# A change to a kernel

A Trainium2 kernel in raw Bass. Each change is traced through the code before it is run; then its result is given, and at the end why.

## The inputs

The reference program's inputs, by name, type and shape:

~~~text
x: float32 [8, 128, 128]
ctx_1024: float32 [8, 120, 128]
mask_BxSxS2_bf0: bool [8, 128, 120]
L0_attn_ln_g: float32 [128]
L0_attn_ln_b: float32 [128]
L0_attn_w_qkvb: float32 [128, 512]
L0_attn_b_qkvb: float32 [512]
L0_attn_w_out: float32 [128, 128]
L0_attn_b_out: float32 [128]
L0_xattn_Wq: float32 [128, 1024]
L0_xattn_Wk: float32 [128, 1024]
L0_xattn_Wv: float32 [128, 1024]
L0_xattn_Wr: float32 [128, 1024]
L0_xattn_ub_w: float32 [64]
L0_xattn_vb_w: float32 [64]
L0_xattn_head_w: float32 [128, 16]
L0_xattn_Wo: float32 [1024, 128]
L0_xattn_ln_g: float32 [128]
L0_xattn_ln_b: float32 [128]
L0_ffn_Wg: float32 [128, 8]
L0_ffn_W1: float32 [8, 128, 176]
L0_ffn_W2: float32 [8, 128, 176]
L0_ffn_W3: float32 [8, 176, 128]
L0_ffn_Ws1: float32 [128, 352]
L0_ffn_Ws2: float32 [128, 352]
L0_ffn_Ws3: float32 [352, 128]
~~~

## The kernel

This version passes the check below. Parts that the changes do not touch are left out, as marked.

~~~python
import concourse.bass as bass
from concourse import mybir
from contextlib import ExitStack
B, T, C = 8, 128, 128
NH, DH = 16, 8
CH = 32
NC = T // CH
J = 120
XH, DK = 16, 64
PAIRS = XH // 2
GB = 4
NG = B // GB
GT = GB * T
EXP, HID = 8, 176
REST = HID - 128
SHID = 352
HCH = EXP + EXP // 2 + 3
BANK = 512
LN_EPS = 1e-5
NORM_EPS = 1e-6
SCALE = float(C) ** -0.5
NEG = -2.0 ** 60
def layer(nc, x, ctxT, mask, w_qkvb, w_out, cols, rows, consts, Wq, Wk, Wv, WrT, Wo, head_w, rot_tab,
# ... lines 24 to 27 left out
    ALU = mybir.AluOpType
    ACT = mybir.ActivationFunctionType
    AX = mybir.AxisListType.X
    ctx = ExitStack()
    with ctx:
        def sb(name, shape, dt=fp32):
            return ctx.enter_context(nc.sbuf_tensor(name, shape, dt))
        def sem(name):
            return ctx.enter_context(nc.semaphore(name))
        hk = sb("hk", [128, PAIRS, B, J])
        hv = sb("hv", [J, B, XH * DK])
# ... lines 39 to 45 left out
        ident = sb("ident", [128, 128])
        same_head = sb("same_head", [128, 128])
# ... lines 48 to 54 left out
        small = sb("small", [128, 16])
        relb = sb("relb", [128, XH])
        st = sb("st", [128, B, 6])
        mv = sb("mv", [128, B, 2])
        rs = sb("rs", [128, B])
        var = sb("var", [128, B])
        neg_half = sb("neg_half", [128, B])
        nmax = sb("nmax", [128, XH * B])
        rsum = sb("rsum", [128, XH * B])
        gate = sb("gate", [128, B, XH])
        rden = sb("rden", [128, 2, GB])
        rt = sb("rt", [128, 12, GB, EXP])
        pw = sb("pw", [128, B, EXP])
        REGION = 26624
        region = sb("region", [128, REGION])
        at = [0]
        def cut(*shape, p=128):
            n = 1
            for s in shape:
                n *= s
            assert at[0] + n <= REGION, at[0] + n
            a = region[0:p, at[0]:at[0] + n]
            at[0] += n
            names = "abcd"[:len(shape)]
            if len(shape) == 1:
                return a
            return a.rearrange(f"p ({' '.join(names)}) -> p {' '.join(names)}",
                               **dict(zip(names, shape)))
        kx = cut(2, CH, B, DH + 1)
        mx = cut(2, CH, B, DH + 1)
        qx = cut(2, CH, B, DH)
        hist = cut(CH, B, DH + 1)
# ... lines 87 to 90 left out
        vT = cut(B * T)
        beta = cut(B * T)
        sel = cut(DH, 128)
        wqkvb_s = cut(4 * C)
        wout_s = cut(C)
        Wk_s = cut(XH * DK)
        Wv_s = cut(XH * DK)
        ctxT_s = cut(B, J)
        sq = z.rearrange("p b t -> p (b t)")
        attT = sq
        kk = xn.rearrange("p b t -> p (b t)")
        gT = kk
        at[0] = 0
        hqu = cut(4, GT)
        wsw = cut(2, GT)
        wrot = cut(4, GT)
# ... lines 107 to 115 left out
        fT = sb("fT", [128, B * T])
        terms = sb("terms", [128, 2, B, 2 * DH + 2])
        upd = sb("upd", [128, 2, B])
        ps = ctx.enter_context(nc.psum_tensor("ps", [128, 8, BANK], fp32))
        ld = {n: sem("ld_" + n) for n in
              ["x0", "x1", "cols", "rows", "ident", "same", "sel", "wqkvb", "wout", "ctx", "Wk", "Wv", "Wq",
               "Wr", "Wo", "tail", "mask", "moe"]}
# ... lines 123 to 126 left out
        zT_ps = sem("zT_ps")
        nT_ready = sem("nT_ready")
        k_ps = sem("k_ps")
        kT_ready = sem("kT_ready")
        sq_ready = sem("sq_ready")
        norm_ps = sem("norm_ps")
        norm_ready = sem("norm_ready")
        small_ready = sem("small_ready")
        beta_ps = sem("beta_ps")
        beta_ready = sem("beta_ready")
        v_ps = sem("v_ps")
        v_ready = sem("v_ready")
        q_ps = sem("q_ps")
# ... lines 140 to 143 left out
        values_ready = sem("values_ready")
        spread_ps = sem("spread_ps")
        spread_ev = sem("spread_ev")
        kx_ready = sem("kx_ready")
        scan_step = sem("scan_step")
        scan_done = sem("scan_done")
        att_ps = sem("att_ps")
        att_ev = sem("att_ev")
        ctxp_ps = sem("ctxp_ps")
        ctxp_ev = sem("ctxp_ev")
# ... lines 154 to 192 left out
        down_used = sem("down_used")
        stored = sem("stored")
        vec = sem("vec")
        pool_own = sem("pool_own")
        CTX_UNITS = [("k", g, p) for g in range(NG) for p in range(PAIRS)] + \
                    [("v", b, h) for b in range(B) for h in range(2)]
        CTX_SPLIT = 16
        NU = NG * XH
        NP = NU // 2
        TURNED, SCORES, SCALED, TURN, VALUES, LAST = 1, 2, 3, 4, 5, 6
        STEPS = NU + LAST
        HALF = XH - 1 + LAST
        POST_AT = {HALF + 1: (0, 1), HALF + 2: (2,), HALF + 3: (3, 4), HALF + 4: (5, 6), HALF + 5: (7, 8),
                   HALF + 6: (9,), HALF + 7: (10,)}
        Z3_AT = HALF + 8
        ROUTE_AT = Z3_AT + 1
        UP_FROM = max(NU, Z3_AT + 1)
        UP_EARLY = STEPS - UP_FROM
        S_BANK, W_BANK, HQ_BANK, PT_BANK, O_BANK, Y_BANK, MISC = 0, 2, 3, 4, 5, 6, 7
        def up_bank(u):
            return 2 if u < 3 or u % 2 == 0 else 0
        def expert(m, e):
            return 2 * e + m - 1
        block = ctx.enter_context(nc.Block())
        @block.sync
        def _(sp):
            for h in range(2):
                sp.dma_start(xs[:, h * GB:(h + 1) * GB, :],
                             x[h * GB:(h + 1) * GB, :, :].rearrange("b t c -> t b c")).then_inc(ld[f"x{h}"], 16)
            sp.dma_start(ident[:, :], consts[:, 0:128]).then_inc(ld["ident"], 16)
            sp.dma_start(wqkvb_s, w_qkvb).then_inc(ld["wqkvb"], 16)
            sp.dma_start(same_head[:, :], consts[:, 128:256]).then_inc(ld["same"], 16)
            sp.dma_start(sel.rearrange("p a b -> p (a b)"), consts[:, 256:256 + DH * 128]).then_inc(ld["sel"], 16)
            sp.dma_start(rows_s[:, :, :].rearrange("p a c -> p (a c)"),
                         rows.rearrange("a c -> (a c)").partition_broadcast(128)).then_inc(ld["rows"], 16)
            sp.dma_start(WrT_s[:, :, :], WrT).then_inc(ld["Wr"], 16)
            sp.dma_start(ctxT_s, ctxT).then_inc(ld["ctx"], 16)
            sp.dma_start(Wk_s, Wk).then_inc(ld["Wk"], 16)
            sp.dma_start(Wv_s, Wv).then_inc(ld["Wv"], 16)
            sp.dma_start(wout_s, w_out).then_inc(ld["wout"], 16)
            sp.dma_start(mask_s[:, :, :], mask).then_inc(ld["mask"], 16)
            sp.dma_start(Wq_s[:, :], Wq).then_inc(ld["Wq"], 16)
            sp.dma_start(turn_s[:, :], rot_tab).then_inc(ld["tail"], 16)
            sp.dma_start(hw_s[:, :], head_w).then_inc(ld["tail"], 16)
            sp.dma_start(Wg_s[:, :], Wg).then_inc(ld["tail"], 16)
            sp.dma_start(Wo_s[:, :, :], Wo).then_inc(ld["Wo"], 16)
            sp.wait_ge(x2_ps, NG)
            sp.dma_start(W1_s, W1).then_inc(ld["moe"], 16)
            sp.dma_start(W2_s, W2).then_inc(ld["moe"], 16)
            sp.dma_start(W3_s, W3).then_inc(ld["moe"], 16)
            for b in range(B):
                sp.wait_ge(down_used, 3 * (b + 1))
                sp.dma_start(out[b, :, :], y3[:, b, :]).then_inc(stored, 16)
            sp.wait_ge(stored, 16 * B)
        @block.gpsimd
        def _(pool):
            nc.gpsimd.memset(neg_half[:, :], -0.5).then_inc(pool_own, 1)
            pool.wait_ge(pool_own, 1)
            def inverse_roots(i, g):
                pool.wait_ge(var_ready, i + 1)
                nc.gpsimd.tensor_tensor(rs[:, g * GB:(g + 1) * GB], var[:, g * GB:(g + 1) * GB],
                                        neg_half[:, 0:GB], ALU.pow).then_inc(rs_ready, 1)
            for i in range(4):
                inverse_roots(i, i % 2)
            pool.wait_ge(xn_ready, B)
            nc.gpsimd.tensor_tensor(xs[:, :, :], xs[:, :, :], xn, ALU.add).then_inc(pool_own, 1)
            pool.wait_ge(pool_own, 2)
            pool.wait_ge(z_ready, B)
            pool.wait_ge(kT_ready, 2)
            kv = kT.rearrange("p (b t) -> p b t", b=B)
            kkv = kk.rearrange("p (b t) -> p b t", b=B)
            nc.gpsimd.memset(kkv[:, :, T - 1:T], 0.0).then_inc(kk_ready, 1)
            nc.gpsimd.tensor_tensor(kkv[:, :, 0:T - 1], kv[:, :, 0:T - 1], kv[:, :, 1:T],
                                    ALU.mult).then_inc(kk_ready, 1)
            pool.wait_ge(ld["rows"], 16)
            nc.gpsimd.tensor_tensor(xs[:, :, :], xs[:, :, :],
                                    rows_s[:, 0:1, :].to_broadcast([128, B, C]), ALU.add).then_inc(base_ready, 1)
            pool.wait_ge(ld["mask"], 16)
            nc.gpsimd.tensor_scalar(maskadd[:, :, :], mask_s[:, :, :], NEG, None, ALU.mult).then_inc(mask_ready, 1)
            for i in range(4, 6):
                inverse_roots(i, i % 2)
            for k in range(NU):
                pool.wait_ge(w_sines, k + 1)
                pool.wait_ge(w_cosines, k + 1)
                nc.gpsimd.tensor_tensor(wrot[:, k % 4, :], wrot[:, k % 4, :], wsw[:, k % 2, :],
                                        ALU.add).then_inc(w_ready, 1)
                for stage in POST_AT.get(k, ()):
                    if stage in (2, 9):
                        inverse_roots(6 + stage // 9, 0)
            for i in range(8, 10):
                inverse_roots(i, 1)
        @block.scalar
        def _(act):
            act.dma_start(cols_s[:, :], cols).then_inc(ld["cols"], 16)
            act.wait_ge(ld["cols"], 16)
            for h in range(2):
                act.wait_ge(zT_ps, h + 1)
                nc.scalar.activation(nT[:, h * GT:(h + 1) * GT], ps[:, h, :], ACT.Identity,
                                     scale=cols_s[:, 0:1], bias=cols_s[:, 1:2]).then_inc(nT_ready, 1)
            for h in range(2):
                act.wait_ge(k_ps, h + 1)
                nc.scalar.activation(sq[:, h * GT:(h + 1) * GT], ps[:, 2 + h, :], ACT.Square,
                                     bias=cols_s[:, 3:4]).then_inc(sq_ready, 1)
                nc.scalar.activation(kT[:, h * GT:(h + 1) * GT], ps[:, 2 + h, :], ACT.Identity,
                                     bias=cols_s[:, 3:4]).then_inc(kT_ready, 1)
            for h in range(2):
                act.wait_ge(norm_ps, h + 1)
                nc.scalar.activation(sq[:, h * GT:(h + 1) * GT], ps[:, 4 + h, :], ACT.Sqrt).then_inc(norm_ready, 1)
            def spread_out(dst, c, u):
                act.wait_ge(spread_ps, 4 * c + u + 1)
                for s in range(2):
                    j = 4 * (u % 2) + 2 * s
                    ins = nc.scalar.activation(
                        dst[:, c % 2, :, :, j:j + 2].rearrange("p t b j -> p j b t"),
                        ps[:, 2 * (u % 2) + s, :].rearrange("p (j b t) -> p j b t", j=2, b=B), ACT.Copy)
                return ins.then_inc(spread_ev, 1)
            def last_column(dst, src, c):
                return nc.scalar.activation(dst[:, c % 2, :, :, DH].rearrange("p t b -> p b t"),
                                            src.rearrange("p (b t) -> p b t", b=B)[:, :, c * CH:(c + 1) * CH],
                                            ACT.Copy)
            def chunk_out(c):
                if c >= 2:
                    act.wait_ge(scan_done, c - 1)
                spread_out(kx, c, 0)
                spread_out(kx, c, 1)
                last_column(kx, gT, c)
                last_column(mx, vT, c).then_inc(kx_ready, 1)
                if c >= 2:
                    act.wait_ge(att_ps, c - 1)
                spread_out(qx, c, 2)
                spread_out(qx, c, 3)
            def ctx_out(i):
                kind, a, h = CTX_UNITS[i]
                act.wait_ge(ctxp_ps, i + 1)
                if kind == "k":
                    nc.scalar.activation(hk[:, h, a * GB:(a + 1) * GB, :],
                                         ps[:, 4 + i % 3, 0:GB * J].rearrange("p (b j) -> p b j", b=GB),
                                         ACT.Copy).then_inc(ctxp_ev, 1)
                else:
                    nc.scalar.activation(hv[:, a, h * BANK:(h + 1) * BANK], ps[0:J, 4 + i % 3, :],
                                         ACT.Copy).then_inc(ctxp_ev, 1)
            def att_out(c):
                act.wait_ge(att_ps, c + 1)
                nc.scalar.activation(attT.rearrange("p (b t) -> p b t", b=B)[:, :, c * CH:(c + 1) * CH],
                                     ps[:, 7, (c % 2) * 256:(c % 2) * 256 + 256]
                                     .rearrange("p (b t) -> p b t", b=B), ACT.Copy).then_inc(att_ev, 1)
            spread_out(kx, 0, 0)
            act.wait_ge(small_ready, 1)
            for h in range(2):
                act.wait_ge(beta_ps, h + 1)
                nc.scalar.activation(beta[:, h * GT:(h + 1) * GT], ps[:, 6 + h, :], ACT.Tanh,
                                     bias=small[:, 0:1], scale=0.5).then_inc(beta_ready, 1)
            spread_out(kx, 0, 1)
            for h in range(2):
# ... lines 347 to 350 left out
            last_column(kx, gT, 0)
            act.wait_ge(values_ready, 1)
            last_column(mx, vT, 0).then_inc(kx_ready, 1)
            for h in range(2):
                act.wait_ge(q_ps, h + 1)
                nc.scalar.activation(qT[:, h * GT:(h + 1) * GT], ps[:, 6 + h, :], ACT.Identity,
                                     bias=cols_s[:, 2:3]).then_inc(q_ready, 1)
            spread_out(qx, 0, 2)
            spread_out(qx, 0, 3)
            act.wait_ge(relb_ps, 1)
            for r in range(2):
                nc.scalar.activation(relb[:, r:XH:2], ps[:, 6 + r, r:XH:2], ACT.Copy).then_inc(relb_ready, 1)
            chunk_out(1)
            for i in range(CTX_SPLIT):
                ctx_out(i)
            att_out(0)
            chunk_out(2)
            for i in range(CTX_SPLIT, len(CTX_UNITS)):
                ctx_out(i)
            att_out(1)
            chunk_out(3)
            att_out(2)
            att_out(3)
            def queries_out(g):
                act.wait_ge(qnT_ps, g + 1)
                nc.scalar.activation(qT[:, g * GT:(g + 1) * GT], ps[:, MISC if g else W_BANK, :],
                                     ACT.Copy).then_inc(qT_ready, 1)
            def hq_out(pair):
                act.wait_ge(hq_ps, pair + 1)
                if pair >= 4:
                    act.wait_ge(s_ps, 2 * (pair - 4) + 2)
                nc.scalar.activation(hqu[:, pair % 4, :], ps[:, HQ_BANK, :], ACT.Identity,
                                     scale=SCALE, bias=small[:, 1:2]).then_inc(hq_ev, 1)
# ... lines 384 to 401 left out
            def outputs_out(pair):
                act.wait_ge(o_ps, 2 * pair + 2)
                if pair >= 2:
                    act.wait_ge(y_ps, pair - 1)
                nc.scalar.activation(oT[:, pair % 2, :, :], ps[:, O_BANK, :].rearrange("p (b i) -> p b i", b=GB),
                                     ACT.Copy).then_inc(oT_ready, 1)
            def z3_out(g):
                act.wait_ge(z3T_ps, g + 1)
                nc.scalar.activation(qT[:, g * GT:(g + 1) * GT], ps[:, MISC, :], ACT.Copy).then_inc(z3T_ready, 1)
            def gate_act(g, i):
                u = g * HCH + i
                act.wait_ge(up_ps, u + 1)
                if u >= 4:
                    act.wait_ge(hid_ready, u - 3)
                nc.scalar.activation(gact[:, u % 4, :], ps[:, up_bank(u), :], ACT.Silu).then_inc(act_ready, 1)
            def route_exponentials(g):
                act.wait_ge(route_sub, g + 1)
                nc.scalar.activation(rt[:, 2, :, :], rt[:, 1, :, :], ACT.Exp).then_inc(route_exp, 1)
            nc.scalar.activation(ident_b[:, :], ident[:, :], ACT.Copy).then_inc(identb_ready, 1)
            queries_out(0)
            hq_out(0)
# ... lines 423 to 450 left out
        def _(dve):
            count = [0]
            norms = [0]
            def own(ins):
                ins.then_inc(vec, 1)
                count[0] += 1
            def settle():
                dve.wait_ge(vec, count[0])
            def stats(src, b0, b1):
                for b in range(b0, b1):
                    own(nc.vector.bn_stats(st[:, b, :], src[:, b, :]))
            def aggregate(b0, b1):
                settle()
                for b in range(b0, b1):
                    own(nc.vector.bn_aggr(mv[:, b, :], st[:, b, :]))
            def variance(b0, b1):
                settle()
                nc.vector.tensor_scalar(var[:, b0:b1], mv[:, b0:b1, 1], LN_EPS, None, ALU.add).then_inc(var_ready, 1)
                norms[0] += 1
            def normalise(dst, src, b0, b1, n, ready=None):
                dve.wait_ge(rs_ready, n)
                for b in range(b0, b1):
                    ins = nc.vector.tensor_scalar(dst[:, b, :], src[:, b, :], mv[:, b, 0:1], rs[:, b:b + 1],
                                                  ALU.subtract, ALU.mult)
                    if ready is None:
                        own(ins)
                    else:
                        ins.then_inc(ready, 1)
# ... lines 479 to 491 left out
            for h in range(2):
                normalise(xn, xs, h * GB, (h + 1) * GB, h + 1, xn_ready)
                dve.wait_ge(xn_ready, (h + 1) * GB)
                stats(xn, h * GB, (h + 1) * GB)
                aggregate(h * GB, (h + 1) * GB)
                variance(h * GB, (h + 1) * GB)
            nc.vector.tensor_scalar(small[:, 3:4], small[:, 2:3], SCALE, None, ALU.mult).then_inc(small_ready, 1)
            for h in range(2):
                normalise(z, xn, h * GB, (h + 1) * GB, h + 3, z_ready)
            dve.wait_ge(norm_ready, 2)
            own(nc.vector.tensor_scalar(sq, sq, NORM_EPS, None, ALU.max))
            settle()
            own(nc.vector.reciprocal(sq, sq))
            dve.wait_ge(beta_ready, 2)
            own(nc.vector.tensor_scalar(beta, beta, 0.5, 0.5, ALU.mult, ALU.add))
            settle()
            own(nc.vector.tensor_tensor(beta, beta, sq, ALU.mult))
            settle()
            own(nc.vector.scalar_tensor_tensor(fT[:, :], beta, -1.0, sq, ALU.mult, ALU.mult))
            settle()
            fv = fT[:, :].rearrange("p (b t) -> p b t", b=B)
            gv = gT.rearrange("p (b t) -> p b t", b=B)
            dve.wait_ge(kk_ps, 2)
            own(nc.vector.memset(gv[:, :, T - 1:T], 0.0))
            for h in range(2):
                nc.vector.tensor_tensor(gv[:, h * GB:(h + 1) * GB, 0:T - 1],
                                        ps[:, 4 + h, :].rearrange("p (b t) -> p b t", b=GB)[:, :, 0:T - 1],
                                        fv[:, h * GB:(h + 1) * GB, 1:T], ALU.mult).then_inc(share_ready, 1)
            dve.wait_ge(v_ready, 2)
            settle()
            nc.vector.tensor_tensor(vT, vT, beta, ALU.mult).then_inc(values_ready, 1)
            def reads(c):
                dve.wait_ge(kx_ready, c + 1)
                ft = fT[:, :].rearrange("p (b t) -> p t b", b=B)[:, c * CH:(c + 1) * CH, :]
                own(nc.vector.tensor_tensor(mx[:, c % 2, :, :, 0:DH], kx[:, c % 2, :, :, 0:DH],
                                            ft.unsqueeze(3).to_broadcast([128, CH, B, DH]), ALU.mult))
                settle()
            def read_state(t, prev):
                return nc.vector.tensor_tensor(terms[:, (t - 1) % 2, :, DH + 1:], hist[:, prev % CH, :, :],
                                               mx[:, (t // CH) % 2, t % CH, :, :], ALU.mult)
            def update(t):
                return nc.vector.tensor_reduce(upd[:, t % 2, :], terms[:, (t - 1) % 2, :, DH:], AX, ALU.add)
            reads(0)
            own(read_state(0, -1))
            settle()
            update(0).then_inc(scan_step, 1)
            for t in range(T):
                c, s = t // CH, t % CH
                done = 1 + 4 * t
                if s == CH - 1 and t < T - 1:
                    reads(c + 1)
                dve.wait_ge(scan_step, done)
                nc.vector.tensor_tensor(terms[:, t % 2, :, 0:DH + 1], kx[:, c % 2, s, :, :],
                                        upd[:, t % 2, :].unsqueeze(2).to_broadcast([128, B, DH + 1]),
                                        ALU.mult).then_inc(scan_step, 1)
                if t < T - 1:
                    read_state(t + 1, t - 1).then_inc(scan_step, 1)
                dve.wait_ge(scan_step, done + 1)
                nc.vector.tensor_tensor(hist[:, t % CH, :, 0:DH], hist[:, (t - 1) % CH, :, 0:DH],
                                        terms[:, t % 2, :, 0:DH], ALU.add).then_inc(scan_step, 1)
                if t < T - 1:
                    dve.wait_ge(scan_step, done + 2)
                    update(t + 1).then_inc(scan_step, 1)
                if s == CH - 1:
                    dve.wait_ge(scan_step, done + (3 if t < T - 1 else 2))
                    dve.wait_ge(spread_ev, 4 * c + 4)
                    nc.vector.tensor_tensor(qx[:, c % 2, :, :, :], hist[:, :, :, 0:DH], qx[:, c % 2, :, :, :],
                                            ALU.mult).then_inc(scan_done, 1)
            dve.wait_ge(base_ready, 1)
            for g in range(NG):
                b0, b1 = g * GB, (g + 1) * GB
                dve.wait_ge(x2_ps, g + 1)
                own(nc.vector.tensor_tensor(xs[:, b0:b1, :], xs[:, b0:b1, :],
                                            ps[:, g, :].rearrange("p (b c) -> p b c", b=GB), ALU.add))
# ... lines 566 to 571 left out
            def maximum(k):
                dve.wait_ge(s_ps, k + 1)
                nc.vector.tensor_reduce(nmax[:, GB * k:GB * k + GB],
                                        ps[:, S_BANK + k % 2, 0:GB * J].rearrange("p (b j) -> p b j", b=GB),
                                        AX, ALU.max, negate=True).then_inc(max_ready, 1)
            def denominators(k):
                dve.wait_ge(p_ready, k + 1)
                own(nc.vector.reciprocal(rden[:, k % 2, :], rsum[:, GB * k:GB * k + GB]))
            def gate_over_denominator(k):
                g, n = k // XH, k % XH
                settle()
                own(nc.vector.tensor_tensor(rden[:, k % 2, :], rden[:, k % 2, :],
                                            gate[:, g * GB:(g + 1) * GB, n], ALU.mult))
            def scale_rows(k):
                settle()
                nc.vector.tensor_tensor(pbuf[:, k % 4, :, :], pbuf[:, k % 4, :, :],
                                        rden[:, k % 2, :].unsqueeze(2).to_broadcast([128, GB, J]),
                                        ALU.mult).then_inc(p_scaled, 1)
            def table(i):
                return turn_s[:, i * T:(i + 1) * T].unsqueeze(1).to_broadcast([128, GB, T])
            def sines(k):
                n = k % XH
                dve.wait_ge(w_swapped, k + 1)
                if k >= 4:
                    dve.wait_ge(s_ps, k - 3)
                nc.vector.scalar_tensor_tensor(wrot[:, k % 4, :].rearrange("p (b i) -> p b i", b=GB),
                                               ps[:, W_BANK, :].rearrange("p (b i) -> p b i", b=GB),
                                               relb[:, n:n + 1], table(0), ALU.add, ALU.mult).then_inc(w_sines, 1)
            def cosines(k):
                v = wsw[:, k % 2, :].rearrange("p (b i) -> p b i", b=GB)
                nc.vector.tensor_tensor(v, v, table(1), ALU.mult).then_inc(w_cosines, 1)
            def turned_out(k):
                dve.wait_ge(pT_ps, k + 1)
                if k >= 4:
                    dve.wait_ge(o_ps, k - 3)
                nc.vector.tensor_copy(pT[:, k % 4, :, :], ps[0:J, PT_BANK, :].rearrange("p (b i) -> p b i", b=GB)
                                      ).then_inc(pT_ready, 1)
# ... lines 609 to 639 left out
            POST = 11
            def logits(g):
                dve.wait_ge(route_ps, g + 1)
                nc.vector.tensor_copy(rt[:, 0, :, :], ps[:, MISC, 0:GB * EXP].rearrange("p (b e) -> p b e", b=GB)
                                      ).then_inc(logits_ready, 1)
# ... lines 645 to 684 left out
            ROUTE = 13
            def hidden(g, i):
                u = g * HCH + i
                dve.wait_ge(act_ready, u + 1)
                if i == 0 and g:
                    dve.wait_ge(down_ps, g * GB * 3)
                nc.vector.tensor_tensor(hid[:, i, :], gact[:, u % 4, :], ps[:, up_bank(u) + 1, :],
                                        ALU.mult).then_inc(hid_ready, 1)
            def experts_sum(b):
                for m in range(3):
                    u = b * 3 + m
                    bank = 4 + u % 3
                    dve.wait_ge(down_ps, u + 1)
                    if m == 0:
                        nc.vector.tensor_tensor(y3[:, b, :], ps[:, bank, 0:C], xs[:, b, :],
                                                ALU.add).then_inc(down_used, 1)
                        continue
                    if m == 1:
                        dve.wait_ge(down_used, u)
                    for e in range(4):
                        ex = expert(m, e)
                        if e or m == 2:
                            settle()
                            dve.wait_ge(down_used, u)
                        ins = nc.vector.scalar_tensor_tensor(
                            y3[:, b, :], ps[:, bank, e * C:(e + 1) * C], pw[:, b, ex:ex + 1],
                            y3[:, b, :], ALU.mult, ALU.add)
                        if e == 3:
                            ins.then_inc(down_used, 1)
                        else:
                            own(ins)
            def attended(g):
                b0, b1 = g * GB, (g + 1) * GB
                dve.wait_ge(y_ps, (g + 1) * PAIRS)
                nc.vector.tensor_tensor(qn[:, b0:b1, :], qn[:, b0:b1, :],
                                        ps[:, Y_BANK, :].rearrange("p (b c) -> p b c", b=GB),
                                        ALU.add).then_inc(y_ready, 1)
            dve.wait_ge(ld["tail"], 48)
            dve.wait_ge(relb_ready, 2)
# ... lines 724 to 767 left out
                if i < ROUTE:
                    route(1, i)
            for b in range(GB, B):
                experts_sum(b)
        @block.tensor
        def _(pe):
            pe.wait_ge(ld["ident"], 16)
            for b in range(B):
                pe.wait_ge(z_ready, b + 1)
                ins = nc.tensor.transpose(ps[:, b // GB, (b % GB) * T:(b % GB + 1) * T], z[:, b, :], ident[:, :])
                if b % GB == GB - 1:
                    ins.then_inc(zT_ps, 1)
            pe.wait_ge(ld["wqkvb"], 16)
            def project(m, bank, done):
                for h in range(2):
                    pe.wait_ge(nT_ready, h + 1)
                    nc.tensor.matmul(ps[:, bank + h, :], wqkvb_s[:, m * C:(m + 1) * C], nT[:, h * GT:(h + 1) * GT],
                                     start=True, stop=True).then_inc(done, 1)
            def spread(c, u):
                src = kT if u < 2 else qT[:, :]
                for j in range(4):
                    ins = nc.tensor.matmul(
                        ps[:, 2 * (u % 2) + j // 2, (j % 2) * 256:(j % 2) * 256 + 256],
                        sel[:, 4 * (u % 2) + j, :],
                        src.rearrange("p (b t) -> p b t", b=B)[:, :, c * CH:(c + 1) * CH],
                        start=True, stop=True)
                ins.then_inc(spread_ps, 1)
            def spread_chunk(c):
                for u in range(4):
                    pe.wait_ge(spread_ev, 4 * c + u - 1)
                    spread(c, u)
            def head_sums(src, ready, bank, done):
                for h in range(2):
                    pe.wait_ge(ready, h + 1)
                    nc.tensor.matmul(ps[:, bank + h, :], same_head[:, :], src[:, h * GT:(h + 1) * GT],
                                     start=True, stop=True).then_inc(done, 1)
            project(1, 2, k_ps)
            pe.wait_ge(ld["same"], 16)
            head_sums(sq, sq_ready, 4, norm_ps)
            project(3, 6, beta_ps)
            pe.wait_ge(ld["sel"], 16)
            pe.wait_ge(kT_ready, 2)
            spread(0, 0)
            spread(0, 1)
            pe.wait_ge(norm_ready, 2)
            pe.wait_ge(kk_ready, 2)
            head_sums(kk, kk_ready, 4, kk_ps)
            pe.wait_ge(spread_ev, 1)
            project(2, 0, v_ps)
            pe.wait_ge(beta_ready, 2)
            project(0, 6, q_ps)
            pe.wait_ge(v_ready, 2)
            pe.wait_ge(q_ready, 2)
            spread(0, 2)
            pe.wait_ge(spread_ev, 2)
            spread(0, 3)
            def ctx_project(i):
                kind, a, h = CTX_UNITS[i]
                if i >= 3:
                    pe.wait_ge(ctxp_ev, i - 2)
                if kind == "k":
                    nc.tensor.matmul(ps[:, 4 + i % 3, 0:GB * J], Wk_s[:, h * 128:(h + 1) * 128],
                                     ctxT_s[:, a * GB:(a + 1) * GB, :],
                                     start=True, stop=True).then_inc(ctxp_ps, 1)
                else:
                    nc.tensor.matmul(ps[0:J, 4 + i % 3, :], ctxT_s[:, a, :], Wv_s[:, h * BANK:(h + 1) * BANK],
                                     start=True, stop=True).then_inc(ctxp_ps, 1)
            def attend(c):
                pe.wait_ge(scan_done, c + 1)
                if c >= 1:
                    pe.wait_ge(att_ev, c)
                for j in range(DH):
                    ins = nc.tensor.matmul(ps[:, 7, (c % 2) * 256:(c % 2) * 256 + 256], wout_s,
                                           qx[:, c % 2, :, :, j].rearrange("p t b -> p b t"),
                                           start=(j == 0), stop=(j == DH - 1))
                ins.then_inc(att_ps, 1)
            pe.wait_ge(ld["Wr"], 16)
            pe.wait_ge(small_ready, 1)
            for n in range(XH):
                r = 64 * (n % 2)
                ins = nc.tensor.matmul(ps[:, 6 + n % 2, n:n + 1], WrT_s[r:r + 64, n // 2, :], small[r:r + 64, 3:4],
                                       start=True, stop=True)
            ins.then_inc(relb_ps, 1)
            spread_chunk(1)
            pe.wait_ge(ld["ctx"], 16)
            pe.wait_ge(ld["Wk"], 16)
            pe.wait_ge(ld["Wv"], 16)
            pe.wait_ge(ld["wout"], 16)
            pe.wait_ge(relb_ready, 2)
            pe.wait_ge(share_ready, 2)
            for i in range(CTX_SPLIT):
                ctx_project(i)
            attend(0)
            spread_chunk(2)
            for i in range(CTX_SPLIT, len(CTX_UNITS)):
                ctx_project(i)
            attend(1)
            spread_chunk(3)
            attend(2)
            attend(3)
            pe.wait_ge(att_ev, 4)
            pe.wait_ge(spread_ev, 4 * NC)
            for b in range(B):
                ins = nc.tensor.transpose(ps[:, b // GB, (b % GB) * C:(b % GB + 1) * C],
                                          attT[:, b * T:(b + 1) * T], ident[:, :])
                if b % GB == GB - 1:
                    ins.then_inc(x2_ps, 1)
            def queries(g):
                for bl in range(GB):
                    pe.wait_ge(qn_ready, g * GB + bl + 1)
                    ins = nc.tensor.transpose(ps[:, MISC if g else W_BANK, bl * T:(bl + 1) * T],
                                              qn[:, g * GB + bl, :], ident[:, :])
                ins.then_inc(qnT_ps, 1)
            def hq_project(pair):
                g, p = pair // PAIRS, pair % PAIRS
                if pair:
                    pe.wait_ge(hq_ev, pair)
                nc.tensor.matmul(ps[:, HQ_BANK, :], Wq_s[:, p * 128:(p + 1) * 128],
                                 qT[:, g * GT:(g + 1) * GT], start=True, stop=True).then_inc(hq_ps, 1)
            def relative(k):
                n, r = k % XH, 64 * (k % 2)
                pe.wait_ge(hq_ev, k // 2 + 1)
                if k:
                    pe.wait_ge(w_swapped, k)
                    pe.wait_ge(w_sines, k)
                nc.tensor.matmul(ps[:, W_BANK, :], WrT_s[r:r + 64, n // 2, :], hqu[r:r + 64, (k // 2) % 4, :],
                                 start=True, stop=True).then_inc(w_ps, 1)
            def scores(k):
                g, n, r = k // XH, k % XH, 64 * (k % 2)
# ... lines 897 to 938 left out
            def gates():
                for b in range(B):
                    ins = nc.tensor.matmul(ps[:, MISC, b * XH:(b + 1) * XH], qT[:, b * T:(b + 1) * T], hw_s[:, :],
                                           start=True, stop=True)
                ins.then_inc(gate_ps, 1)
            def turn_z3(g):
                for bl in range(GB):
                    pe.wait_ge(z3_ready, g * GB + bl + 1)
                    ins = nc.tensor.transpose(ps[:, MISC, bl * T:(bl + 1) * T], qn[:, g * GB + bl, :], ident[:, :])
                ins.then_inc(z3T_ps, 1)
            def route(g):
                pe.wait_ge(z3T_ready, g + 1)
                for bl in range(GB):
                    b = g * GB + bl
                    ins = nc.tensor.matmul(ps[:, MISC, bl * EXP:(bl + 1) * EXP], qT[:, b * T:(b + 1) * T], Wg_s[:, :],
                                           start=True, stop=True)
                ins.then_inc(route_ps, 1)
# ... lines 956 to 1040 left out
    def heads(w):
        return np.ascontiguousarray(w.reshape(C, DK, XH).transpose(0, 2, 1).reshape(C, XH * DK))
    def by_pair(w):
        return np.ascontiguousarray(w.reshape(DK, PAIRS, 2, C).transpose(2, 0, 1, 3).reshape(128, PAIRS, C))
# ... lines 1045 to 1051 left out
    ident = (p[:, None] == p[None, :]).astype(np.float32)
# ... lines 1053 to 1090 left out
def kernel(**inputs):
# ... lines 1092 to 1098 left out
    for name, a in laid.items():
        a = np.ascontiguousarray(a)
        arrays[f"in_{name}"] = a
        args.append(nc.dram_tensor(f"in_{name}", a.shape, mb.dt.from_np(a.dtype), kind="ExternalInput").ap())
    args.append(nc.dram_tensor("out", (B, T, C), mb.dt.float32, kind="ExternalOutput").ap())
# ... lines 1104 to 1107 left out
~~~

## The check

Each version is built for the chip and then run in the instruction-level simulator with its race detector on. The run must end, and the outputs must be finite and agree with the reference within bounds. A version can fail by a data race, a semaphore race, a deadlock, NaN or inf, wrong values, a read of memory that it has not written, or a refusal by the build. The simulator fills memory that was never written with NaN and refuses most reads of bytes that still belong to an earlier tile.

## Change 1, to the kernel above

~~~diff
--- before.py
+++ after.py
@@ -58,7 +58,8 @@
         mv = sb("mv", [128, B, 2])
         rs = sb("rs", [128, B])
         var = sb("var", [128, B])
-        neg_half = sb("neg_half", [128, B])
+        neg_half = sb("neg_half", [128, B * NH])
+        inv = sb("inv", [128, B * NH])
         nmax = sb("nmax", [128, XH * B])
         rsum = sb("rsum", [128, XH * B])
         gate = sb("gate", [128, B, XH])
@@ -97,6 +98,7 @@
         Wv_s = cut(XH * DK)
         ctxT_s = cut(B, J)
         sq = z.rearrange("p b t -> p (b t)")
+        inv_x = vT
         attT = sq
         kk = xn.rearrange("p b t -> p (b t)")
         gT = kk
@@ -130,7 +132,11 @@
         kT_ready = sem("kT_ready")
         sq_ready = sem("sq_ready")
         norm_ps = sem("norm_ps")
-        norm_ready = sem("norm_ready")
+        norm_max = sem("norm_max")
+        inv_ready = sem("inv_ready")
+        inv_spread = sem("inv_spread")
+        inv_ps = sem("inv_ps")
+        inv_used = sem("inv_used")
         small_ready = sem("small_ready")
         beta_ps = sem("beta_ps")
         beta_ready = sem("beta_ready")
@@ -196,7 +202,10 @@
         pool_own = sem("pool_own")
         CTX_UNITS = [("k", g, p) for g in range(NG) for p in range(PAIRS)] + \
                     [("v", b, h) for b in range(B) for h in range(2)]
-        CTX_SPLIT = 16
+        CTX_PARTS = (6, 16, 23, len(CTX_UNITS))
+        SCAN_OPS = 5
+        CTX_LATE = T - 20
+        TAIL = 8
         NU = NG * XH
         NP = NU // 2
         TURNED, SCORES, SCALED, TURN, VALUES, LAST = 1, 2, 3, 4, 5, 6
@@ -219,6 +228,8 @@
             for h in range(2):
                 sp.dma_start(xs[:, h * GB:(h + 1) * GB, :],
                              x[h * GB:(h + 1) * GB, :, :].rearrange("b t c -> t b c")).then_inc(ld[f"x{h}"], 16)
+            sp.dma_start(ctxT_s, ctxT).then_inc(ld["ctx"], 16)
+            sp.dma_start(Wk_s, Wk).then_inc(ld["Wk"], 16)
             sp.dma_start(ident[:, :], consts[:, 0:128]).then_inc(ld["ident"], 16)
             sp.dma_start(wqkvb_s, w_qkvb).then_inc(ld["wqkvb"], 16)
             sp.dma_start(same_head[:, :], consts[:, 128:256]).then_inc(ld["same"], 16)
@@ -226,8 +237,6 @@
             sp.dma_start(rows_s[:, :, :].rearrange("p a c -> p (a c)"),
                          rows.rearrange("a c -> (a c)").partition_broadcast(128)).then_inc(ld["rows"], 16)
             sp.dma_start(WrT_s[:, :, :], WrT).then_inc(ld["Wr"], 16)
-            sp.dma_start(ctxT_s, ctxT).then_inc(ld["ctx"], 16)
-            sp.dma_start(Wk_s, Wk).then_inc(ld["Wk"], 16)
             sp.dma_start(Wv_s, Wv).then_inc(ld["Wv"], 16)
             sp.dma_start(wout_s, w_out).then_inc(ld["wout"], 16)
             sp.dma_start(mask_s[:, :, :], mask).then_inc(ld["mask"], 16)
@@ -256,6 +265,8 @@
                 inverse_roots(i, i % 2)
             pool.wait_ge(xn_ready, B)
             nc.gpsimd.tensor_tensor(xs[:, :, :], xs[:, :, :], xn, ALU.add).then_inc(pool_own, 1)
+            pool.wait_ge(norm_max, 1)
+            nc.gpsimd.tensor_tensor(inv[:, :], inv[:, :], neg_half[:, :], ALU.pow).then_inc(inv_ready, 1)
             pool.wait_ge(pool_own, 2)
             pool.wait_ge(z_ready, B)
             pool.wait_ge(kT_ready, 2)
@@ -284,6 +295,20 @@
         @block.scalar
         def _(act):
             act.dma_start(cols_s[:, :], cols).then_inc(ld["cols"], 16)
+            def ctx_out(i):
+                kind, a, h = CTX_UNITS[i]
+                act.wait_ge(ctxp_ps, i + 1)
+                if kind == "k":
+                    nc.scalar.activation(hk[:, h, a * GB:(a + 1) * GB, :],
+                                         ps[:, 4 + i % 3, 0:GB * J].rearrange("p (b j) -> p b j", b=GB),
+                                         ACT.Copy).then_inc(ctxp_ev, 1)
+                else:
+                    nc.scalar.activation(hv[:, a, h * BANK:(h + 1) * BANK], ps[0:J, 4 + i % 3, :],
+                                         ACT.Copy).then_inc(ctxp_ev, 1)
+            def ctx_part_out(part):
+                for i in range(CTX_PARTS[part - 1] if part else 0, CTX_PARTS[part]):
+                    ctx_out(i)
+            ctx_part_out(0)
             act.wait_ge(ld["cols"], 16)
             for h in range(2):
                 act.wait_ge(zT_ps, h + 1)
@@ -295,9 +320,6 @@
                                      bias=cols_s[:, 3:4]).then_inc(sq_ready, 1)
                 nc.scalar.activation(kT[:, h * GT:(h + 1) * GT], ps[:, 2 + h, :], ACT.Identity,
                                      bias=cols_s[:, 3:4]).then_inc(kT_ready, 1)
-            for h in range(2):
-                act.wait_ge(norm_ps, h + 1)
-                nc.scalar.activation(sq[:, h * GT:(h + 1) * GT], ps[:, 4 + h, :], ACT.Sqrt).then_inc(norm_ready, 1)
             def spread_out(dst, c, u):
                 act.wait_ge(spread_ps, 4 * c + u + 1)
                 for s in range(2):
@@ -321,16 +343,6 @@
                     act.wait_ge(att_ps, c - 1)
                 spread_out(qx, c, 2)
                 spread_out(qx, c, 3)
-            def ctx_out(i):
-                kind, a, h = CTX_UNITS[i]
-                act.wait_ge(ctxp_ps, i + 1)
-                if kind == "k":
-                    nc.scalar.activation(hk[:, h, a * GB:(a + 1) * GB, :],
-                                         ps[:, 4 + i % 3, 0:GB * J].rearrange("p (b j) -> p b j", b=GB),
-                                         ACT.Copy).then_inc(ctxp_ev, 1)
-                else:
-                    nc.scalar.activation(hv[:, a, h * BANK:(h + 1) * BANK], ps[0:J, 4 + i % 3, :],
-                                         ACT.Copy).then_inc(ctxp_ev, 1)
             def att_out(c):
                 act.wait_ge(att_ps, c + 1)
                 nc.scalar.activation(attT.rearrange("p (b t) -> p b t", b=B)[:, :, c * CH:(c + 1) * CH],
@@ -361,15 +373,14 @@
             for r in range(2):
                 nc.scalar.activation(relb[:, r:XH:2], ps[:, 6 + r, r:XH:2], ACT.Copy).then_inc(relb_ready, 1)
             chunk_out(1)
-            for i in range(CTX_SPLIT):
-                ctx_out(i)
+            ctx_part_out(1)
             att_out(0)
             chunk_out(2)
-            for i in range(CTX_SPLIT, len(CTX_UNITS)):
-                ctx_out(i)
+            ctx_part_out(2)
             att_out(1)
             chunk_out(3)
             att_out(2)
+            ctx_part_out(3)
             att_out(3)
             def queries_out(g):
                 act.wait_ge(qnT_ps, g + 1)
@@ -498,17 +509,20 @@
             nc.vector.tensor_scalar(small[:, 3:4], small[:, 2:3], SCALE, None, ALU.mult).then_inc(small_ready, 1)
             for h in range(2):
                 normalise(z, xn, h * GB, (h + 1) * GB, h + 3, z_ready)
-            dve.wait_ge(norm_ready, 2)
-            own(nc.vector.tensor_scalar(sq, sq, NORM_EPS, None, ALU.max))
+            dve.wait_ge(norm_ps, 1)
+            nc.vector.tensor_scalar(inv[:, :], ps[:, 4, 0:B * NH], NORM_EPS ** 2, None, ALU.max).then_inc(norm_max, 1)
+            dve.wait_ge(inv_ready, 1)
+            for h in range(2):
+                nc.vector.tensor_copy(inv_x[:, h * GT:(h + 1) * GT].rearrange("p (n j) -> p n j", j=DH),
+                                      inv[:, h * GB * NH:(h + 1) * GB * NH].unsqueeze(2)
+                                      .to_broadcast([128, GB * NH, DH])).then_inc(inv_spread, 1)
+            dve.wait_ge(beta_ready, 2)
+            dve.wait_ge(inv_ps, 1)
+            r = ps[:, 6:8, :].rearrange("p a n -> p (a n)")
+            own(nc.vector.scalar_tensor_tensor(beta, beta, 1.0, r, ALU.add, ALU.mult))
             settle()
-            own(nc.vector.reciprocal(sq, sq))
-            dve.wait_ge(beta_ready, 2)
-            own(nc.vector.tensor_scalar(beta, beta, 0.5, 0.5, ALU.mult, ALU.add))
-            settle()
-            own(nc.vector.tensor_tensor(beta, beta, sq, ALU.mult))
-            settle()
-            own(nc.vector.scalar_tensor_tensor(fT[:, :], beta, -1.0, sq, ALU.mult, ALU.mult))
-            settle()
+            nc.vector.scalar_tensor_tensor(fT[:, :], beta, -0.5, r, ALU.mult, ALU.mult).then_inc(inv_used, 1)
+            dve.wait_ge(inv_used, 1)
             fv = fT[:, :].rearrange("p (b t) -> p b t", b=B)
             gv = gT.rearrange("p (b t) -> p b t", b=B)
             dve.wait_ge(kk_ps, 2)
@@ -519,44 +533,56 @@
                                         fv[:, h * GB:(h + 1) * GB, 1:T], ALU.mult).then_inc(share_ready, 1)
             dve.wait_ge(v_ready, 2)
             settle()
-            nc.vector.tensor_tensor(vT, vT, beta, ALU.mult).then_inc(values_ready, 1)
-            def reads(c):
+            nc.vector.scalar_tensor_tensor(vT, beta, 0.5, vT, ALU.mult, ALU.mult).then_inc(values_ready, 1)
+            def reads(t):
+                c, s = t // CH, t % CH
                 dve.wait_ge(kx_ready, c + 1)
-                ft = fT[:, :].rearrange("p (b t) -> p t b", b=B)[:, c * CH:(c + 1) * CH, :]
-                own(nc.vector.tensor_tensor(mx[:, c % 2, :, :, 0:DH], kx[:, c % 2, :, :, 0:DH],
-                                            ft.unsqueeze(3).to_broadcast([128, CH, B, DH]), ALU.mult))
-                settle()
+                ft = fT[:, :].rearrange("p (b t) -> p t b", b=B)[:, t, :]
+                return nc.vector.tensor_tensor(mx[:, c % 2, s, :, 0:DH], kx[:, c % 2, s, :, 0:DH],
+                                               ft.unsqueeze(2).to_broadcast([128, B, DH]), ALU.mult)
             def read_state(t, prev):
                 return nc.vector.tensor_tensor(terms[:, (t - 1) % 2, :, DH + 1:], hist[:, prev % CH, :, :],
                                                mx[:, (t // CH) % 2, t % CH, :, :], ALU.mult)
             def update(t):
                 return nc.vector.tensor_reduce(upd[:, t % 2, :], terms[:, (t - 1) % 2, :, DH:], AX, ALU.add)
-            reads(0)
+            def attend(c, s0, s1):
+                nc.vector.tensor_tensor(qx[:, c % 2, s0:s1, :, :], hist[:, s0:s1, :, 0:DH], qx[:, c % 2, s0:s1, :, :],
+                                        ALU.mult).then_inc(scan_done, 1)
+            own(reads(0))
+            own(reads(1))
+            settle()
             own(read_state(0, -1))
             settle()
             update(0).then_inc(scan_step, 1)
             for t in range(T):
                 c, s = t // CH, t % CH
-                done = 1 + 4 * t
-                if s == CH - 1 and t < T - 1:
-                    reads(c + 1)
+                done = SCAN_OPS * t + 1
+                if t + 2 < T:
+                    reads(t + 2).then_inc(scan_step, 1)
                 dve.wait_ge(scan_step, done)
+                n = done + (1 if t + 2 < T else 0)
                 nc.vector.tensor_tensor(terms[:, t % 2, :, 0:DH + 1], kx[:, c % 2, s, :, :],
                                         upd[:, t % 2, :].unsqueeze(2).to_broadcast([128, B, DH + 1]),
                                         ALU.mult).then_inc(scan_step, 1)
                 if t < T - 1:
                     read_state(t + 1, t - 1).then_inc(scan_step, 1)
-                dve.wait_ge(scan_step, done + 1)
+                dve.wait_ge(scan_step, n + 1)
                 nc.vector.tensor_tensor(hist[:, t % CH, :, 0:DH], hist[:, (t - 1) % CH, :, 0:DH],
                                         terms[:, t % 2, :, 0:DH], ALU.add).then_inc(scan_step, 1)
                 if t < T - 1:
-                    dve.wait_ge(scan_step, done + 2)
+                    dve.wait_ge(scan_step, n + 2)
                     update(t + 1).then_inc(scan_step, 1)
-                if s == CH - 1:
-                    dve.wait_ge(scan_step, done + (3 if t < T - 1 else 2))
+                if t == T - 1 - TAIL:
+                    dve.wait_ge(scan_step, n + 3)
                     dve.wait_ge(spread_ev, 4 * c + 4)
-                    nc.vector.tensor_tensor(qx[:, c % 2, :, :, :], hist[:, :, :, 0:DH], qx[:, c % 2, :, :, :],
-                                            ALU.mult).then_inc(scan_done, 1)
+                    attend(c, 0, CH - TAIL)
+                elif t == T - 1:
+                    dve.wait_ge(scan_step, n + 2)
+                    attend(c, CH - TAIL, CH)
+                elif s == CH - 1:
+                    dve.wait_ge(scan_step, n + 3)
+                    dve.wait_ge(spread_ev, 4 * c + 4)
+                    attend(c, 0, CH)
             dve.wait_ge(base_ready, 1)
             for g in range(NG):
                 b0, b1 = g * GB, (g + 1) * GB
@@ -771,6 +797,23 @@
                 experts_sum(b)
         @block.tensor
         def _(pe):
+            def ctx_project(i):
+                kind, a, h = CTX_UNITS[i]
+                if i >= 3:
+                    pe.wait_ge(ctxp_ev, i - 2)
+                if kind == "k":
+                    nc.tensor.matmul(ps[:, 4 + i % 3, 0:GB * J], Wk_s[:, h * 128:(h + 1) * 128],
+                                     ctxT_s[:, a * GB:(a + 1) * GB, :],
+                                     start=True, stop=True).then_inc(ctxp_ps, 1)
+                else:
+                    nc.tensor.matmul(ps[0:J, 4 + i % 3, :], ctxT_s[:, a, :], Wv_s[:, h * BANK:(h + 1) * BANK],
+                                     start=True, stop=True).then_inc(ctxp_ps, 1)
+            def ctx_part(part):
+                for i in range(CTX_PARTS[part - 1] if part else 0, CTX_PARTS[part]):
+                    ctx_project(i)
+            pe.wait_ge(ld["ctx"], 16)
+            pe.wait_ge(ld["Wk"], 16)
+            ctx_part(0)
             pe.wait_ge(ld["ident"], 16)
             for b in range(B):
                 pe.wait_ge(z_ready, b + 1)
@@ -803,43 +846,49 @@
                                      start=True, stop=True).then_inc(done, 1)
             project(1, 2, k_ps)
             pe.wait_ge(ld["same"], 16)
-            head_sums(sq, sq_ready, 4, norm_ps)
+            pe.wait_ge(ctxp_ev, CTX_PARTS[0])
+            pe.wait_ge(sq_ready, 2)
+            for b in range(B):
+                ins = nc.tensor.matmul(ps[:, 4, b * NH:(b + 1) * NH], sq[:, b * T:(b + 1) * T],
+                                       same_head[:, :].rearrange("p (h j) -> p h j", j=DH)[:, :, 0],
+                                       start=True, stop=True)
+            ins.then_inc(norm_ps, 1)
             project(3, 6, beta_ps)
             pe.wait_ge(ld["sel"], 16)
             pe.wait_ge(kT_ready, 2)
             spread(0, 0)
             spread(0, 1)
-            pe.wait_ge(norm_ready, 2)
+            pe.wait_ge(beta_ready, 2)
+            for b in range(B):
+                pe.wait_ge(inv_spread, b // GB + 1)
+                ins = nc.tensor.matmul(ps[:, 6 + b // GB, (b % GB) * T:(b % GB + 1) * T],
+                                       inv_x[:, b * C:(b + 1) * C],
+                                       ident[:, :], start=True, stop=True)
+            ins.then_inc(inv_ps, 1)
+            pe.wait_ge(norm_max, 1)
             pe.wait_ge(kk_ready, 2)
             head_sums(kk, kk_ready, 4, kk_ps)
             pe.wait_ge(spread_ev, 1)
             project(2, 0, v_ps)
-            pe.wait_ge(beta_ready, 2)
+            pe.wait_ge(inv_used, 1)
             project(0, 6, q_ps)
             pe.wait_ge(v_ready, 2)
             pe.wait_ge(q_ready, 2)
             spread(0, 2)
             pe.wait_ge(spread_ev, 2)
             spread(0, 3)
-            def ctx_project(i):
-                kind, a, h = CTX_UNITS[i]
-                if i >= 3:
-                    pe.wait_ge(ctxp_ev, i - 2)
-                if kind == "k":
-                    nc.tensor.matmul(ps[:, 4 + i % 3, 0:GB * J], Wk_s[:, h * 128:(h + 1) * 128],
-                                     ctxT_s[:, a * GB:(a + 1) * GB, :],
-                                     start=True, stop=True).then_inc(ctxp_ps, 1)
-                else:
-                    nc.tensor.matmul(ps[0:J, 4 + i % 3, :], ctxT_s[:, a, :], Wv_s[:, h * BANK:(h + 1) * BANK],
-                                     start=True, stop=True).then_inc(ctxp_ps, 1)
             def attend(c):
-                pe.wait_ge(scan_done, c + 1)
+                cuts = (0, CH) if c < NC - 1 else (0, CH - TAIL, CH)
                 if c >= 1:
                     pe.wait_ge(att_ev, c)
-                for j in range(DH):
-                    ins = nc.tensor.matmul(ps[:, 7, (c % 2) * 256:(c % 2) * 256 + 256], wout_s,
-                                           qx[:, c % 2, :, :, j].rearrange("p t b -> p b t"),
-                                           start=(j == 0), stop=(j == DH - 1))
+                o = ps[:, 7, (c % 2) * 256:(c % 2) * 256 + 256].rearrange("p (b t) -> p b t", b=B)
+                for part in range(len(cuts) - 1):
+                    pe.wait_ge(scan_done, c + 1 + part)
+                    t0, t1 = cuts[part], cuts[part + 1]
+                    for j in range(DH):
+                        ins = nc.tensor.matmul(o[:, :, t0:t1], wout_s,
+                                               qx[:, c % 2, t0:t1, :, j].rearrange("p t b -> p b t"),
+                                               start=(j == 0), stop=(j == DH - 1))
                 ins.then_inc(att_ps, 1)
             pe.wait_ge(ld["Wr"], 16)
             pe.wait_ge(small_ready, 1)
@@ -849,21 +898,19 @@
                                        start=True, stop=True)
             ins.then_inc(relb_ps, 1)
             spread_chunk(1)
-            pe.wait_ge(ld["ctx"], 16)
-            pe.wait_ge(ld["Wk"], 16)
             pe.wait_ge(ld["Wv"], 16)
             pe.wait_ge(ld["wout"], 16)
             pe.wait_ge(relb_ready, 2)
             pe.wait_ge(share_ready, 2)
-            for i in range(CTX_SPLIT):
-                ctx_project(i)
+            ctx_part(1)
             attend(0)
             spread_chunk(2)
-            for i in range(CTX_SPLIT, len(CTX_UNITS)):
-                ctx_project(i)
+            ctx_part(2)
             attend(1)
             spread_chunk(3)
             attend(2)
+            pe.wait_ge(scan_step, SCAN_OPS * CTX_LATE)
+            ctx_part(3)
             attend(3)
             pe.wait_ge(att_ev, 4)
             pe.wait_ge(spread_ev, 4 * NC)
~~~

### Trace

1. Hunks in order.
- `neg_half` grows to [128, 128], and a new `inv` [128, 128] is added.
- `inv_x` is a new name for `vT`.
- Semaphore `norm_ready` goes. `norm_max`, `inv_ready`, `inv_spread`, `inv_ps` and `inv_used` come.
- `CTX_SPLIT` becomes `CTX_PARTS` (6, 16, 23, 32), and `SCAN_OPS` 5, `CTX_LATE` 108 and `TAIL` 8 are added.
- The `ctxT_s` and `Wk_s` loads move earlier.
- Pool gains a pow on `inv`.
- Scalar: `ctx_out` moves up and runs in parts, and the Sqrt evictions go.
- Vector: the norm chain is rewritten through banks 4 and 6:8, `reads` becomes per step, and scan counts and `attend` pieces change.
- Tensor: context part 0 comes first (banks 4 to 6), norm sums go to bank 4 columns 0:128, the inverse is transposed into banks 6 and 7, and attend(3) is cut at 24.

2. Early context units. Units 0 to 5 use `4 + i % 3`: banks 4, 5, 6, 4, 5, 6. Unit 3 waits `ctxp_ev` 1, unit 5 waits 3. Can the norm matmuls overwrite bank 4, or `project(3, 6, beta_ps)` bank 6, too soon? `pe.wait_ge(ctxp_ev, CTX_PARTS[0])` requires all six evictions. Scalar performs them before the `nT` work, needing only `ctxp_ps`, and Tensor needs only the `ctx` and `Wk` loads and, from unit 3 on, the eviction of the unit three before, so nothing cycles here.

3. Norm sums. Each `ps[:, 4, b*16:(b+1)*16]` is `sq_b.T @ same_head[:, ::8]`, giving [t, h] for 128 columns in all. `sq_ready` 2 precedes it. The column choice assumes heads are runs of eight channels; `_layout` is left out, though the `(n j)` copy uses the same ordering. Vector waits `norm_ps`, writes `inv` from bank 4, then raises `norm_max`. Pool raises the value to -0.5 using `neg_half`, whose memset covers the full width and is awaited by `pool_own` 1. Pool operands are all SBUF, so they are legal. Vector reads `inv` after `inv_ready`. The rewrite of bank 4 by `head_sums(kk, ...)` is behind `norm_max`.

4. `inv_x` shares bytes with `vT`. Could the v eviction land before the transpose has read them? `project(2, 0, v_ps)` follows the inverse matmuls on Tensor, and the Trainium skill's TensorE page states that matmuls start and complete in program order. Scalar's v eviction lines are partly left out; its producer is that projection. Each half is written before its `inv_spread` increment, and b = 0 waits 1, b = 4 waits 2.

5. Banks 6 and 7. Tanh reads them, and `beta_ready` 2 precedes the inverse matmuls. Vector waits `beta_ready` and `inv_ps`, and the two `scalar_tensor_tensor` that write `beta` and `fT` each have one PSUM tensor, `r`, beside an SBUF one. The Trainium skill's PSUM page allows at most one tensor input from PSUM. `project(0, 6, q_ps)` waits `inv_used`, raised by the last read. Arithmetic: beta = (1 + tanh)·r, fT = -0.5·beta·r, v factor 0.5·beta. That equals the former 0.5(1 + tanh)/norm forms, with the floor squared to 1e-12. The `beta` write is settled before `fT`, and `vT` is written after `settle()`.

6. Waits that left with the Sqrt block. Tensor's `norm_ready` wait guarded bank 4 against the Sqrt read; `norm_max` replaces it. Pool's new wait cannot cycle: `norm_max` needs `norm_ps`, which needs `sq` from Scalar, and Pool's four `inverse_roots` calls come earlier.

7. Later context parts. Part 1 begins at unit 6 in bank 4, after `relb_ready` 2 and `share_ready` 2; parts 2 and 3 use banks 4 to 6 while attend uses bank 7. Scalar's order (part 1, att 0, chunk 2, part 2, att 1, chunk 3, att 2, part 3, att 3) matches Tensor's. Tensor waits `scan_step` 540 = 5·108 before part 3, a count reached near t = 108. The attend(3) halves are sequential groups on disjoint columns, so the second `start` harms no open group.

8. Scan counts, t = 0. Before the loop `update(0)` leaves `scan_step` at 1; `reads(0)` and `reads(1)` count on `vec`. `done = SCAN_OPS * t + 1` = 1, met. Then `reads(2)` makes 2, so n = 2; terms 3, `read_state` 4, hist 5, update 6. The wait before hist is n+1 = 3 (terms), and before update n+2 = 4 (`read_state`). Both are right.

9. Middle trip, t = 31. done = 156. Reads(33) 157 = n, terms 158, `read_state` 159, hist 160, update 161. The attend wait n+3 = 160 covers hist, and `scan_done` becomes 1. `reads(32)` at t = 30 waits `kx_ready` 2, supplied by `chunk_out(1)`, which waits on no `scan_done`. `reads(64)` at t = 62 needs `chunk_out(2)`, which waits `scan_done` 1, already raised at t = 31. No cycle there. A product written by `reads(t + 2)` is first read one iteration later, behind that iteration's `done` wait.

10. Tail piece, t = 119. done = 596, n = 597, hist = n+3 = 600. The wait n+3 is met, then `attend(3, 0, 24)` raises `scan_done` to 4, which Tensor's first half of attend(3) expects.

11. Last trips. Does `5 * t + 1` still equal the increments issued once `if t + 2 < T` stops being true? At t = 125 the read is `reads(127)`, so five increments take the count from 626 to 631. At t = 126 done = 631, met. `t + 2 < T` is 128 < 128, false, so n = 631: terms 632, `read_state` 633, hist 634, `update(127)` 635. Only four increments occur.

12. At t = 127, done = 5·127 + 1 = 636. Independent total before this trip: 1 initial + 126 reads + 127 each of terms, `read_state`, hist and update = 1 + 126 + 508 = 635. There is no `reads` at t = 127, so the next instruction is `dve.wait_ge(scan_step, done)` with 636 against 635. Every printed increment of `scan_step` sits on the Vector stream in this loop or in the one `update(0)` before it; the waiting engine would itself have to issue the missing one. The deleted form, `1 + 4 * t`, asked for 509 at t = 127, just the total of its printed increments by then, so it gives no hint of an unseen extra increment.

13. Consequence. Vector stops at t = 127, so `attend(c, CH - TAIL, CH)` never runs and `scan_done` stays at 4. Tensor's second half of attend(3) waits `scan_done` 5, `att_ps` 4 is never raised, and Scalar stops in `att_out(3)`. The store loop on the sync queue waits for `down_used` that cannot arrive.

14. Weighing. The early bank reuse and the `vT` alias are ordered by the waits quoted. The scan off-by-one is independent of schedule: the final trip asks for 636 while 635 is the most that can exist. The forecast is a hang near the end of the scan.

Verdict before the run: it deadlocks (chance of passing: 3 in 100).

### Result

The version deadlocked.

~~~text
DeadlockException: Deadlock detected!
simulate(): machine quiescent with 53 timeline(s) still parked — deadlock:
  core 0 I-117: parked on SemWait { wait: SyncWait { sync_type: semaphore, id: 118, ant_name: Some("var_ready"), wait_mode: sem_ge_imm, wait_value: Some(5), wait_reg: None }, receive_overhead_ns: 35 }
  core 0 I-2152: parked on SemWait { wait: SyncWait { sync_type: semaphore, id: 147, ant_name: Some("scan_step"), wait_mode: sem_ge_imm, wait_value: Some(636), wait_reg: None }, receive_overhead_ns: 7 }
  core 0 I-3390: parked on SemWait { wait: SyncWait { sync_type: semaphore, id: 148, ant_name: Some("scan_done"), wait_mode: sem_ge_imm, wait_value: Some(5), wait_reg: None }, receive_overhead_ns: 29 }
[cut]
~~~

## Trying a fix

Steps 11 and 12 found this fault: I-2152 is Vector's `scan_step` wait for 636 against a total of 635. I-3390, Tensor's `scan_done` wait for 5, follows from it as in step 13. The repair must ask for 635 at t = 127. The message is cut.

~~~diff
--- before.py
+++ after.py
@@ -557,5 +557,5 @@
             for t in range(T):
                 c, s = t // CH, t % CH
-                done = SCAN_OPS * t + 1
+                done = SCAN_OPS * t + (1 if t < T - 1 else 0)
                 if t + 2 < T:
                     reads(t + 2).then_inc(scan_step, 1)
~~~

At t = 127 `done` and `n` become 635. The product raises the count to 636, which the wait n + 1 asks for, and the `hist` add to 637, which n + 2 asks for. The second `attend` then raises `scan_done` to 5. Trips up to 126 keep their counts, and the 540 wait is untouched. Values and races past the scan have not been run, but the quoted waits order them. Chance of passing: 90 in 100.

The patched version passed the check.

The run confirms the count: with 635 asked for at t = 127, the last trip finishes, the second `attend` reaches Tensor and the outputs agree with the reference; the patched version was not run on a chip. The patch cures the fault. It gives up no overlap and no part of the change, since `done` differs from the failing version on the last trip alone. No other printed line needs the same repair.

## Why change 1 failed

A closed-form target such as `SCAN_OPS * t + 1` is right at a trip's wait only if every earlier trip made all its increments. `reads(t + 2)` already stops counting at t = 126, one trip before the last wait.

Before the change, `1 + 4 * t` was safe: its conditional increments, under `if t < T - 1`, were skipped only on the last trip, which no later trip counts.

The failing version was not run on a chip. The Trainium skill's page on debugging hangs lists unsatisfiable semaphore waits as a usual cause. The wait for 636 is one whatever the timing, so the kernel would be expected to hang on a chip too.

The trace in hindsight. The forecast was right, and steps 11 and 12 decided it.

Step 13 is false in one clause: "The store loop on the sync queue waits for `down_used`". The sync queue stops earlier, at `sp.wait_ge(x2_ps, NG)`, because the transposes that raise `x2_ps` follow attend(3) on Tensor; the store loop is not reached.

Step 4's v eviction and step 3's head layout rested on left-out lines. The patched version keeps the bank reuse and the `vT` alias and passes, so in the simulator those doubts are settled; on a chip they are not run.

To carry over. When a closed-form semaphore target multiplies a per-trip increment count and one increment is conditional, recount the total at every wait from the first trip that skips it onwards, the waits of later trips included.
